# A change to a kernel

A Trainium2 kernel in Tile for eight cores. Each change is traced through the code before it is run; then its result is given, and at the end why.

## The inputs

From the reference program:

~~~python
kernel_name = 'mk_seq_postln_d2_jaxref_r8_374d21'
~~~

The reference program's inputs, by name, type and shape, before any split over the cores:

~~~text
L0_attn_x: bfloat16 [32, 256, 128]
L0_attn_W_qkv: bfloat16 [384, 128]
L0_attn_b_qkv: bfloat16 [384]
L0_attn_W_out: bfloat16 [128, 128]
L0_attn_b_out: bfloat16 [128]
L0_ffn_gate_w: bfloat16 [8, 128]
L0_ffn_w1: bfloat16 [8, 128, 128]
L0_ffn_b1: bfloat16 [8, 128]
L0_ffn_w2: bfloat16 [8, 128, 128]
L0_ffn_b2: bfloat16 [8, 128]
L0_ffn_w3: bfloat16 [8, 128, 128]
L0_ffn_b3: bfloat16 [8, 128]
L0_ffn_sw1: bfloat16 [128, 128]
L0_ffn_sb1: bfloat16 [128]
L0_ffn_sw2: bfloat16 [128, 128]
L0_ffn_sb2: bfloat16 [128]
L0_ffn_sw3: bfloat16 [128, 128]
L0_ffn_sb3: bfloat16 [128]
L1_attn_w_qkv: bfloat16 [128, 384]
L1_attn_b_qkv: bfloat16 [384]
L1_attn_w_out: bfloat16 [128, 128]
L1_attn_b_out: bfloat16 [128]
L1_attn_w_gate: bfloat16 [128, 128]
L1_attn_b_gate: bfloat16 [128]
L1_attn_pos_bias: bfloat16 [44, 16]
L1_ffn_gate_w: bfloat16 [8, 128]
L1_ffn_expert_w: bfloat16 [8, 128, 128]
~~~

## The kernel

This version passes the check below.

~~~python
import numpy as np
import ml_dtypes
import concourse.bass as bass
import concourse.tile as tile
from concourse import mybir
F32 = mybir.dt.float32
BF = mybir.dt.bfloat16
OP = mybir.AluOpType
ACTF = mybir.ActivationFunctionType
AX = mybir.AxisListType
EPS = 1e-5
SLOTS = [4, 3, 2, 1, 0, 8, 6, 16, 12, 32, 24, 64, 48, 128, 96, 192]
PAD = 192
SHIFT, LIM, LOW, TB = (8.0, 20.0), (88.0, 100.0), (24.0, 50.0), 40.0
def input_shard_spec():
    return {"L0_attn_x": (("core_a", "core_b", "hbm"), None, None)}
def _bf(a):
    return np.asarray(a, np.float32).astype(ml_dtypes.bfloat16)
def _host_consts():
    h = np.arange(16)
    slopes = 2.0 ** (-h / 2.0)
    i = np.arange(128)
    T = np.exp(-slopes[None, :, None] * np.abs(i[:, None, None] - i[None, None, :]))
    T[:, 0:2] *= np.exp(TB)
    ident = np.eye(128)
    bones = np.zeros((128, 16))
    bones[np.arange(128), np.arange(128) // 8] = 1.0
    sel = np.zeros((128, 8, 128))
    for e in range(8):
        sel[e, e, :] = 1.0
    n = np.arange(256)
    lo, hi = n < 128, n >= 128
    pat = np.stack([np.where(hi, n - 128, 0), np.where(hi, 1, 0), np.where(lo, 128 - n, 0), np.where(lo, 1, 0)]).astype(np.float64)
    augq = np.zeros((4, 32, 256))
    augq[:, 8:12] = pat
    augq[:, 12:16] = pat
    augk = np.zeros((4, 4, 32, 256))
    r8 = np.sqrt(8.0)
    for g in range(4):
        for j in range(4):
            s = slopes[4 * g + j] * r8
            w = min(4 * g + j, 2) // 2
            cd, tb = r8 * (SHIFT[w] + (TB if w == 0 else 0.0)), r8 * SHIFT[w]
            v = np.stack([np.where(lo, -s, 0), np.where(lo, -tb - s * (128 - n), -cd), np.where(hi, -s, 0), np.where(hi, -tb - s * (n - 128), -cd)])
            vh = _bf(v).astype(np.float64)
            vl = v - vh
            augk[g, j, 8:12] = vh
            augk[g, j, 12:16] = vl
    rows = np.zeros((4, 8, 2, 4, 2, 256))
    rows[:, :, 0] = augq[:, None, 8:16, None, None].transpose(0, 2, 1, 3, 4, 5).reshape(4, 8, 1, 1, 256)
    rows[:, :, 1] = augk[:, :, 8:16].transpose(1, 2, 0, 3)[:, :, :, None]
    spread = np.zeros((128, 128))
    spread[np.arange(32), np.arange(32) // 8 * 32 + 8 + np.arange(32) % 8] = 1.0
    c = np.concatenate([ident, bones, spread, sel.reshape(128, 1024)], axis=1)
    return _bf(c), _bf(T.reshape(128, 2048)), np.eye(128, dtype=np.float32), _bf(rows.reshape(32, 4096)), np.concatenate([np.abs(i[:, None, None] + np.array([0, 128])[None, :, None] - n[None, None, :]).astype(np.float32).reshape(128, 512), np.tile(-slopes * np.sqrt(8.0), (128, 1)).astype(np.float32)], axis=1)
C_ID, C_BO, C_SP, C_SEL, C_END = 0, 128, 144, 272, 1296
def kernel(tc, ins, outs):
    nc = tc.nc
    out = outs[0]
    hc, hT, hI, hR, hD = _host_consts()
    d_c = nc.inline_tensor(hc, name="kc_consts")
    d_T = nc.inline_tensor(hT, name="kc_alibi")
    d_I = nc.inline_tensor(hI, name="kc_ident")
    d_D = nc.inline_tensor(hD, name="kc_dist")
    d_R = nc.inline_tensor(hR, name="kc_rows")
    V, S, P, G = nc.vector, nc.scalar, nc.tensor, nc.gpsimd
    from contextlib import ExitStack
    st = ExitStack()
    with st:
        cp = st.enter_context(tc.sbuf_pool(name="const", bufs=1))
        wp = st.enter_context(tc.sbuf_pool(name="work", bufs=2))
        ps = st.enter_context(tc.psum_pool(name="ps", bufs=1))
        dp = st.enter_context(tc.tile_pool(name="dr", bufs=1, space=bass.MemoryType.DRAM))
        def in_order(i):
            tc.stamp_issue_order_token(i.ins, "act_table")
        BUFS = {"ma": 1, "mb": 1, "s2": 2, "o": 2}
        def bank(tag, shape, dt=F32):
            return ps.tile(shape, dt, tag=tag, bufs=BUFS[tag], name=tag)
        stA = cp.tile([128, 128], BF, name="stA")
        stB = cp.tile([128, 128], BF, name="stB")
        wqe = cp.tile([128, 2, 4, 4, 32], BF, name="wqe")
        stE = cp.tile([128, 128], BF, name="stE")
        stO = cp.tile([128, 128], BF, name="stO")
        zw = cp.tile([128, 512], BF, name="zw")
        V.memset(zw[:], 0.0)
        rt = cp.tile([128, 5, 256], BF, name="rt")
        V.memset(rt[:], 0.0)
        G.memset(stE[:], 0.0)
        G.memset(wqe[:], 0.0)
        G.memset(stO[:], 0.0)
        kM = wp.tile([128, 4, 2, 4, 256], BF, tag="prod", bufs=1, name="kM")
        q_A = wp.tile([128, 4, 2, 256], BF, tag="xsq0", bufs=1, name="q_A")
        q_C = wp.tile([128, 4, 2, 256], BF, tag="xsq1", bufs=1, name="q_C")
        V.memset(kM[:, 0:1], 0.0)
        G.memset(kM[:, 1:2], 0.0)
        V.memset(kM[:, 3:4], 0.0)
        G.memset(stA[:], 0.0)
        G.memset(stB[:], 0.0)
        x_sb = cp.tile([128, 8, 128], BF, name="x_sb")
        xv = ins["L0_attn_x"].rearrange("b (t p) c -> p (b t) c", p=128)
        cc_t = cp.tile([128, C_END], BF, name="cc_t")
        wq_sb = cp.tile([128, 3, 128], BF, name="wq_sb")
        bqkv = ins["L0_attn_b_qkv"]
        b1qkv = ins["L1_attn_b_qkv"]
        LD = nc.sync.dma_start
        sp_order = tc.manual_schedule(engines={mybir.EngineType.SP, mybir.EngineType.Pool, mybir.EngineType.PE, mybir.EngineType.DVE})
        sp_order.__enter__()
        LD(out=wq_sb[:], in_=ins["L0_attn_W_qkv"].rearrange("(k p) i -> p k i", p=128))
        S.dma_start(out=cc_t[:, 0:C_SEL], in_=d_c[:, 0:C_SEL])
        dR = d_R.rearrange("(j r) (k g i m) -> j r k g i m", j=4, k=2, g=4, i=2)
        S.dma_start(out=rt[0:32], in_=d_R.rearrange("r (k i m) -> r k i m", k=8, i=2)[:, 3:8, 0])
        LD(out=x_sb[:, 0:4, :], in_=xv[:, 0:4, :])
        LD(out=stE[4:12, :].rearrange("g (j r) -> g j r", j=4)[:, :, 0:8], in_=bqkv[0:256].rearrange("(g j d) -> g j d", g=8, j=4))
        LD(out=stE[2:4, :], in_=bqkv[0:256].rearrange("(k c) -> k c", k=2))
        LD(out=cc_t[:, C_SEL:C_END], in_=d_c[:, C_SEL:C_END])
        T_sb = cp.tile([128, 16, 128], BF, name="T_sb")
        LD(out=T_sb[:, 0:4], in_=d_T[:, 0:512].rearrange("p (h n) -> p h n", h=4))
        LD(out=stO[1:2, :], in_=bqkv[256:384].unsqueeze(0))
        LD(out=stO[0:1, :], in_=ins["L0_attn_b_out"][:].unsqueeze(0))
        LD(out=x_sb[:, 4:8, :], in_=xv[:, 4:8, :])
        LD(out=T_sb[:, 4:16], in_=d_T[:, 512:2048].rearrange("p (h n) -> p h n", h=12))
        idf = cp.tile([128, 128], F32, name="idf")
        w1_sb = cp.tile([128, 9, 128], BF, name="w1_sb")
        w3_sb = cp.tile([128, 9, 128], BF, name="w3_sb")
        w2_sb = cp.tile([128, 9, 128], BF, name="w2_sb")
        b2a = cp.tile([128, 128], BF, name="b2a")
        pbb = cp.tile([128, 44, 16], BF, name="pbb")
        wqkv1 = cp.tile([128, 384], BF, name="wqkv1")
        wg1 = cp.tile([128, 128], BF, name="wg1")
        wo1 = cp.tile([128, 128], BF, name="wo1")
        ew_sb = cp.tile([128, 8, 128], BF, name="ew_sb")
        vpad = dp.tile([4, PAD + 256, 128], BF, name="vpad")
        cdr = dp.tile([4, 8, 256], BF, name="cdr")
        zt = cp.tile([96, 256], BF, name="zt")
        wo_sb = cp.tile([128, 128], BF, name="wo_sb")
        mhalf = cp.tile([128, 4], F32, name="mhalf")
        def mid_loads():
            LD(out=wo_sb[:], in_=ins["L0_attn_W_out"][:, :])
            LD(out=pbb[:].rearrange("p a h -> p (a h)"), in_=ins["L1_attn_pos_bias"].rearrange("a h -> (a h)").partition_broadcast(128))
        def aug_qC():
            for j in range(4):
                LD(out=q_C[32 * j + 8:32 * j + 16], in_=dR[j][:, 0])
        def late_loads():
            LD(out=stA[2:3, :], in_=ins["L1_attn_b_out"][:].unsqueeze(0))
            LD(out=stA[3:4, :].rearrange("o (d h) -> o d h", d=8), in_=b1qkv[256:384].rearrange("(h d) -> d h", h=16).unsqueeze(0), allow_slow_non_contiguous=True)
            for nm, r, k in [("L0_ffn_b1", 0, 8), ("L0_ffn_sb1", 8, 1), ("L0_ffn_b3", 9, 8), ("L0_ffn_sb3", 17, 1), ("L0_ffn_gate_w", 18, 8), ("L1_ffn_gate_w", 26, 8)]:
                LD(out=stB[r:r + k, :], in_=ins[nm][:].unsqueeze(0) if k == 1 else ins[nm][:, :])
            LD(out=stB[34:36, :], in_=b1qkv[0:256].rearrange("(k c) -> k c", k=2))
            LD(out=stB[36:37, :].rearrange("o (d h) -> o d h", d=8), in_=ins["L1_attn_b_gate"][:].rearrange("(h d) -> d h", h=16).unsqueeze(0), allow_slow_non_contiguous=True)
            G.memset(mhalf[:], -0.5)
            LD(out=idf[:], in_=d_I[:, :])
        def weight_loads():
            G.memset(b2a[:], 0.0)
            for t, a, b in ((w1_sb, "L0_ffn_w1", "L0_ffn_sw1"), (w3_sb, "L0_ffn_w3", "L0_ffn_sw3"), (w2_sb, "L0_ffn_w2", "L0_ffn_sw2")):
                LD(out=t[:, 8, :], in_=ins[b][:, :])
                LD(out=t[:, 0:8, :], in_=ins[a].rearrange("e d i -> d e i"))
            LD(out=b2a[0:8, :], in_=ins["L0_ffn_b2"][:, :])
            LD(out=b2a[8:9, :], in_=ins["L0_ffn_sb2"][:].unsqueeze(0))
            LD(out=wqkv1[:], in_=ins["L1_attn_w_qkv"][:, :])
            LD(out=wg1[:], in_=ins["L1_attn_w_gate"][:, :])
            wov = ins["L1_attn_w_out"].rearrange("(h d) o -> d h o", h=16)
            for d in range(8):
                LD(out=wo1[16 * d:16 * d + 16, :], in_=wov[d])
            LD(out=ew_sb[:], in_=ins["L1_ffn_expert_w"].rearrange("e d c -> d e c"))
            G.memset(zt[:], 0.0)
            for b in range(4):
                LD(out=vpad[b, 0:PAD, :].rearrange("(p r) c -> p (r c)", p=96), in_=zt[:])
        ident = cc_t[:, C_ID:C_ID + 128]
        bones = cc_t[:, C_BO:C_BO + 16]
        sel = cc_t[:, C_SEL:C_SEL + 1024].rearrange("p (e m) -> p e m", e=8)
        def warm(n):
            t = bank("s2", [128, 2, 512])
            for i in range(n):
                P.matmul(t[:, i % 2], lhsT=zw[:, 0:128], rhs=zw[:], start=True, stop=True)
        warm(5)
        pw = bank("ma", [128, 3, 128], BF)
        for k in range(3):
            P.transpose(pw[:, k, :], wq_sb[:, k, :], ident)
        for k in range(2):
            V.tensor_copy(out=wqe[:, k, :, :, 0:8], in_=pw[:, k, :].rearrange("p (g j d) -> p g j d", g=4, j=4))
        wqT = cp.tile([128, 3, 128], BF, name="wqT")
        S.copy(wqT[:], pw[:])
        wvT = wqT[:, 2, :]
        xT = cp.tile([128, 1024], BF, name="xT")
        def load_xT(hf):
            px = bank("ma" if hf else "mb", [128, 4, 128], BF)
            for t in range(4):
                P.transpose(px[:, t, :], x_sb[:, 4 * hf + t, :], ident)
            yield
            V.tensor_copy(out=xT[:, hf * 512:(hf + 1) * 512], in_=px[:].rearrange("p t c -> p (t c)"))
        colA = cp.tile([128, 16], F32, name="colA")
        def bias_mm(dst, row, start, stop=False, lo=0, hi=128):
            P.matmul(dst, lhsT=sel[:, row, :], rhs=(stO if row < 2 else stA)[:, lo:hi], start=start, stop=stop, skip_group_check=True)
        colB = cp.tile([128, 40], F32, name="colB")
        gTb = cp.tile([128, 2, 8], BF, name="gTb")
        bgh = cp.tile([128, 1], F32, name="bgh")
        woT = cp.tile([128, 128], BF, name="woT")
        def woT_prep():
            p3 = bank("mb", [128, 128], BF)
            P.transpose(p3[:], wo_sb[:], ident)
            yield
            V.tensor_copy(out=woT[:], in_=p3[:])
        def late_prep():
            p2 = bank("mb", [128, 128], BF)
            P.transpose(p2[:], stB[:], ident)
            yield
            V.tensor_copy(out=colB[:], in_=p2[:, 0:40])
            V.tensor_copy(out=gTb[:].rearrange("p l e -> p (l e)"), in_=p2[:, 18:34])
            V.tensor_scalar(out=bgh[:], in0=colB[:, 36:37], scalar1=0.5, scalar2=None, op0=OP.mult)
        va = cp.tile([128, 8, 16, 9], BF, name="va")
        G.memset(va[:, :, :, 8:9], 1.0)
        def proj_v(hf):
            t = 4 * hf
            pv = bank("ma" if hf else "o", [128, 4, 128])
            for u in range(4):
                if u == 2:
                    yield
                P.matmul(pv[:, u, :], lhsT=xT[:, (t + u) * 128:(t + u + 1) * 128], rhs=wvT, start=True, stop=False, skip_group_check=True)
                bias_mm(pv[:, u, :], 1, False, True)
            yield
            V.tensor_copy(out=va[:, t:t + 4, :, 0:8], in_=pv[:].rearrange("p t (h d) -> p t h d", h=16))
        PQ, KS = {}, {}
        def proj(g, k):
            t = PQ[g, k] = bank("o" if (g, k) == (0, 0) else "s2" if g == 0 else "mb" if k or g == 3 else "ma", [128, 512])[:]
            P.matmul(t, lhsT=wqe[:, k, g, :, :].rearrange("p j r -> p (j r)"), rhs=xT[:, 0:512], start=True, stop=False)
            P.matmul(t, lhsT=cc_t[:, C_SP:C_SP + 128], rhs=rt[:, k * (g + 1)].unsqueeze(1).to_broadcast([128, 2, 256]), start=False, stop=True)
        def put_q(g):
            V.tensor_scalar(out=q_A[:, g].rearrange("p b n -> p (b n)"), in0=PQ[g, 0], scalar1=colA[:, 4 + g:5 + g], scalar2=None, op0=OP.add)
        def put_k(g):
            KS[g] = wp.tile([128, 2, 256], BF, tag="sl", bufs=4, name="ks")
            V.tensor_scalar(out=KS[g][:].rearrange("p b n -> p (b n)"), in0=PQ[g, 1], scalar1=colA[:, 8 + g:9 + g], scalar2=None, op0=OP.add)
            if g > 1:
                for j in range(4):
                    LD(out=kM[32 * j:32 * j + 32, g, :, j, :], in_=KS[g][32 * j:32 * j + 32])
        def spread_k(eng, g, j, i=slice(0, 2)):
            eng.tensor_copy(out=kM[32 * j:32 * j + 32, g, i, j, :], in_=KS[g][32 * j:32 * j + 32, i])
        qk_dr = dp.tile([2, 128, 2, 2, 256], BF, name="qk_dr")
        SQ = []
        DK = [None, None]
        def dense_mm(hf, k):
            if hf:
                t = bank("mb" if k else "ma", [128, 512])[:]
            else:
                if k == 0:
                    PQ["d"] = bank("s2", [128, 2, 512])
                t = PQ["d"][:, k]
            PQ["d", hf, k] = t
            P.matmul(t, lhsT=wqT[:, k, :], rhs=xT[:, hf * 512:(hf + 1) * 512], start=True, stop=True)
        def dense_put(hf, k):
            if DK[hf] is None:
                DK[hf] = wp.tile([128, 2, 512], BF, tag="dk", bufs=2, name="dk")
            if not SQ:
                SQ.append(wp.tile([128, 2, 3, 512], BF, tag="cB", bufs=2, name="sq"))
            dk = DK[hf]
            if hf:
                V.tensor_scalar(out=dk[:, k, :], in0=PQ["d", hf, k], scalar1=colA[:, 2 + k:3 + k], scalar2=None, op0=OP.add)
            else:
                S.activation(out=dk[:, k, :], in_=PQ["d", hf, k], func=ACTF.Identity, bias=colA[:, 2 + k:3 + k])
            LD(out=qk_dr[hf, :, k].rearrange("c i n -> c (i n)"), in_=dk[:, k])
        def dense_square(hf, k):
            G.tensor_tensor(out=SQ[0][:, hf, k], in0=DK[hf][:, k], in1=DK[hf][:, k], op=OP.mult)
        def dense_cross(hf):
            (V if hf else G).tensor_tensor(out=SQ[0][:, hf, 2], in0=DK[hf][:, 0], in1=DK[hf][:, 1], op=OP.mult)
        def load_qC():
            for j in range(4):
                LD(out=q_C[32 * j:32 * j + 8], in_=qsrc(1, j)[:, 0])
        def qsrc(hf, j):
            return qk_dr[hf].rearrange("(g j d) k i n -> j d k g i n", g=4, j=4)[j]
        def next_keys(i):
            for j in range(4):
                LD(out=kM[32 * j:32 * j + 8, :, i, j, :], in_=qsrc(1, j)[:, 1, :, i])
        def q_of(g, b):
            return q_C[:, g, b - 2] if b >= 2 else q_A[:, g, b]
        flag = cp.tile([1, 1], mybir.dt.int32, name="flag")
        mask = cp.tile([128, 1], mybir.dt.int32, name="mask")
        ones16 = cp.tile([16, 128], BF, name="ones16")
        G.memset(ones16[:], 1.0)
        lims = cp.tile([16, 2], F32, name="lims")
        nbones = cp.tile([128, 16], BF, name="nbones")
        G.tensor_scalar(out=nbones[:], in0=bones, scalar1=-1.0, scalar2=None, op0=OP.mult)
        for sl_, w in ((slice(0, 16), 1), (slice(0, 2), 0)):
            G.memset(lims[sl_, 0:1], 8.0 * LIM[w] ** 2)
            G.memset(lims[sl_, 1:2], 8.0 ** 0.5 * LOW[w])
        at_all = cp.tile([128, 4, 2, 128], BF, name="at_all")
        G.memset(at_all[:], 0.0)
        def bound():
            sq = SQ[0]
            n2 = bank("mb", [128, 8, 3, 16])
            for u in range(8):
                for k in range(3):
                    P.matmul(n2[:, u, k, :], lhsT=sq[:, u // 4, k, (u % 4) * 128:(u % 4) * 128 + 128], rhs=nbones[:] if k == 2 else bones, start=True, stop=True)
            yield
            m2 = wp.tile([128, 3, 16], BF, tag="m2", bufs=1, name="m2")
            V.tensor_reduce(out=m2[:], in_=n2[:].rearrange("p u k h -> p k h u"), axis=AX.X, op=OP.max)
            yield
            pt = bank("mb", [16, 3, 128], BF)
            for k in range(3):
                P.transpose(pt[:, k, :], m2[:, k, :], ident)
            yield
            mm = wp.tile([16, 3], F32, tag="mm", bufs=1, name="mm")
            V.tensor_reduce(out=mm[:], in_=pt[:], axis=AX.X, op=OP.max)
            ok = wp.tile([16, 1], BF, tag="ok", bufs=1, name="ok")
            V.tensor_scalar(out=ok[:], in0=mm[:, 0:1], scalar1=mm[:, 1:2], scalar2=lims[:, 0:1], op0=OP.mult, op1=OP.is_le)
            V.scalar_tensor_tensor(out=ok[:], in0=mm[:, 2:3], scalar=lims[:, 1:2], in1=ok[:], op0=OP.is_le, op1=OP.mult)
            yield
            pc = bank("mb", [128, 1])
            P.matmul(pc[:], lhsT=ones16[:], rhs=ok[:], start=True, stop=True)
            yield
            V.tensor_scalar(out=flag[:], in0=pc[0:1, :], scalar1=15.5, scalar2=None, op0=OP.is_le)
            V.tensor_scalar(out=mask[:], in0=pc[:], scalar1=15.5, scalar2=None, op0=OP.is_ge)
            yield
        def slow_attn():
            r8 = float(8 ** 0.5)
            unsafe = nc.values_load(flag[0:1, 0:1], min_val=0, max_val=1)
            with tc.If(unsafe != 0):
                qkx = wp.tile([8, 2, 2, 256], BF, tag="vs", bufs=6, name="qkx")
                fb = wp.tile([128, 2048], F32, tag="cB", bufs=2, name="fb")
                hb = wp.tile([128, 2048], BF, tag="vs", bufs=6, name="hb")
                dist = fb[:, 0:512].rearrange("p (t m) -> p t m", t=2)
                LD(out=fb[:, 0:528], in_=d_D[:, :])
                with tc.For_i(0, 2, 1) as fh:
                    with tc.For_i(0, 2, 1) as fi:
                        vv = hb[:, 1024:1280].rearrange("p (t h d) -> p t h d", t=2, h=16)
                        V.tensor_copy(out=vv, in_=va[:, bass.ds(fh * 4 + fi * 2, 2), :, 0:8])
                        with tc.For_i(0, 8, 1) as hp:
                            for k in range(2):
                                LD(out=qkx[:, k].unsqueeze(2), in_=qk_dr[bass.ds(fh, 1), bass.ds(hp * 16, 16), k, bass.ds(fi, 1), :].rearrange("a (h d) i n -> d h (a i) n", h=2))
                            for nb in range(2):
                                s = bank("ma", [128, 2, 256])
                                z = fb[:, 528:1040].rearrange("p (j m) -> p j m", j=2)
                                sml = fb[:, 1040:1046]
                                for j in range(2):
                                    P.matmul(s[:, j, :], lhsT=qkx[:, 0, j, nb * 128:nb * 128 + 128], rhs=qkx[:, 1, j, :], start=True, stop=True)
                                for j in range(2):
                                    V.scalar_tensor_tensor(out=z[:, j, :], in0=dist[:, nb, :], scalar=fb[:, bass.ds(hp * 2 + (512 + j), 1)], in1=s[:, j, :], op0=OP.mult, op1=OP.add)
                                V.tensor_reduce(out=sml[:, 0:2], in_=z, axis=AX.X, op=OP.max)
                                V.tensor_scalar(out=sml[:, 2:4], in0=sml[:, 0:2], scalar1=-1.0 / r8, scalar2=None, op0=OP.mult)
                                p = hb[:, 0:512].rearrange("p (j m) -> p j m", j=2)
                                for j in range(2):
                                    in_order(S.activation(out=p[:, j, :], in_=z[:, j, :], func=ACTF.Exp, scale=1.0 / r8, bias=sml[:, 2 + j:3 + j], accum_out=sml[:, 4 + j:5 + j]))
                                pt = bank("mb", [128, 2, 2, 128], BF)
                                for j in range(2):
                                    for mb in range(2):
                                        P.transpose(pt[:, j, mb, :], p[:, j, mb * 128:mb * 128 + 128], ident)
                                pT = hb[:, 512:1024].rearrange("p (j t n) -> p j t n", j=2, t=2)
                                V.tensor_copy(out=pT, in_=pt[:])
                                o = bank("ma", [128, 2, 8])
                                for j in range(2):
                                    for mb in range(2):
                                        P.matmul(o[:, j, :], lhsT=pT[:, j, mb, :], rhs=vv[:, mb, bass.ds(hp * 2 + j, 1), :].rearrange("p a d -> p (a d)"), start=(mb == 0), stop=(mb == 1))
                                V.reciprocal(out=sml[:, 4:6], in_=sml[:, 4:6])
                                V.tensor_tensor(out=hb[:, bass.ds(hp * 16 + (1280 + nb * 128), 16)].rearrange("p (j d) -> p j d", j=2), in0=o[:], in1=sml[:, 4:6].unsqueeze(2).to_broadcast([128, 2, 8]), op=OP.mult)
                        V.tensor_copy(out=at_all[:, bass.ds(fh * 2 + fi, 1)], in_=hb[:, 1280:1536].rearrange("p (a t c) -> p a t c", a=1, t=2))
        x1 = cp.tile([128, 8, 128], F32, name="x1")
        def layer_norm(z, dst, nt, eng, sfx=""):
            stt = wp.tile([128, nt, 6], F32, tag="bnst" + sfx, bufs=1, name="bnst")
            mv = wp.tile([128, nt, 2], F32, tag="bnmv" + sfx, bufs=1, name="bnmv")
            rs = wp.tile([128, nt], F32, tag="rs" + sfx, bufs=1, name="rs")
            for t in range(nt):
                V.bn_stats(out=stt[:, t, :], in_=z[:, t, :])
            for t in range(nt):
                V.bn_aggr(out=mv[:, t, :], in_=stt[:, t, :])
            G.tensor_scalar(out=rs[:], in0=mv[:, :, 1], scalar1=EPS, scalar2=None, op0=OP.add)
            G.tensor_tensor(out=rs[:], in0=rs[:], in1=mhalf[:, 0:nt], op=OP.pow)
            yield
            if "S" in eng:
                nm = wp.tile([128, nt], F32, tag="nm" + sfx, bufs=1, name="nm")
                V.scalar_tensor_tensor(out=nm[:], in0=mv[:, :, 0], scalar=-1.0, in1=rs[:], op0=OP.mult, op1=OP.mult)
            for t in range(nt):
                if eng[t % len(eng)] == "V":
                    V.tensor_scalar(out=dst[:, t, :], in0=z[:, t, :], scalar1=mv[:, t, 0:1], scalar2=rs[:, t:t + 1], op0=OP.subtract, op1=OP.mult)
                else:
                    S.activation(out=dst[:, t, :], in_=z[:, t, :], func=ACTF.Identity, scale=rs[:, t:t + 1], bias=nm[:, t:t + 1])
            yield
        seqg = [(0, 0), (1, 0), (0, 1), (1, 1), (0, 2), (0, 3), (1, 2), (1, 3)] + [(b, g) for b in (2, 3) for g in range(4)]
        pairs = [(b, g, pr) for b, g in seqg for pr in range(2)]
        sq, o_seq = {}, {}
        def scores(n):
            if n >= len(pairs):
                return
            b, g, pr = pairs[n]
            s = sq[n] = bank("s2", [128, 2, 2, 256])
            for mb in range(2):
                for jj in range(2):
                    P.matmul(s[:, jj, mb, :], lhsT=kM[:, g, b % 2, 2 * pr + jj, mb * 128:mb * 128 + 128], rhs=q_of(g, b), start=True, stop=True)
        def values(b, h, o, p):
            for jj in range(2):
                for nb in range(2):
                    for mb in range(2):
                        P.matmul(o[:, nb, h + jj, :], lhsT=p[:, jj, mb, nb * 128:nb * 128 + 128], rhs=va[:, 2 * b + mb, h + jj, :], start=(mb == 0), stop=(mb == 1))
        def attn0_run(hook):
            for n, (b, g, pr) in enumerate(pairs):
                if b not in o_seq:
                    o_seq[b] = bank("o", [128, 2, 16, 9])
                o, s = o_seq[b], sq.pop(n)
                p = wp.tile([128, 2, 2, 256], BF, tag="p", bufs=4, name="p")
                in_order(S.activation(out=p[:], in_=s[:], func=ACTF.Exp, scale=float(8 ** -0.5)))
                h = 4 * g + 2 * pr
                diag = bass.AP(tensor=p[:].tensor, offset=p[:].offset, ap=[p[:].ap[0], [512, 2], [384, 2], [1, 128]])
                V.tensor_tensor(out=diag, in0=diag, in1=T_sb[:, h:h + 2, :].unsqueeze(2).to_broadcast([128, 2, 2, 128]), op=OP.mult)
                scores(n + 2)
                if n:
                    values(*prev)
                prev = (b, h, o, p)
                hook(n)
            values(*prev)
        def attn0_fin(b, idle=0):
            mt = ("ma", "mb")[b % 2]
            o = o_seq[b]
            r = wp.tile([128, 2, 16], F32, tag="rec", name="rec")
            V.reciprocal(out=r[:], in_=o[:, :, :, 8])
            at = wp.tile([128, 2, 16, 8], BF, tag="at", name="at")
            V.tensor_tensor(out=at[:], in0=o[:, :, :, 0:8], in1=r[:].unsqueeze(3).to_broadcast([128, 2, 16, 8]), op=OP.mult)
            for _ in range(1 + idle):
                yield
            V.copy_predicated(out=at_all[:, b].rearrange("p t c -> p (t c)"), mask=mask[:].to_broadcast([128, 256]), data=at[:].rearrange("p t h d -> p (t h d)"))
            yield
            pt = bank(mt, [128, 2, 128], BF)
            for t in range(2):
                P.transpose(pt[:, t, :], at_all[:, b, t], ident)
            yield
            aT = wp.tile([128, 2, 128], BF, tag="aT", name="aT")
            V.tensor_copy(out=aT[:], in_=pt[:])
            yield
            py = bank(mt, [128, 2, 128])
            for t in range(2):
                P.matmul(py[:, t, :], lhsT=aT[:, t, :], rhs=woT[:], start=True, stop=False, skip_group_check=True)
                bias_mm(py[:, t, :], 0, False)
                P.matmul(py[:, t, :], lhsT=ident, rhs=x_sb[:, 2 * b + t, :], start=False, stop=True, skip_group_check=True)
            yield
            ln = layer_norm(py[:], x1[:, 2 * b:2 * b + 2, :], 2, "V", str(b % 2))
            next(ln)
            yield
            yield
            next(ln)
            yield
        cTs = [cp.tile([128, 512], BF, name=f"cT{h}") for h in range(2)]
        def prep_cT():
            for h in range(2):
                G.memset(cTs[h][:], 0.0)
                G.memset(cTs[h][0:9, :], 1.0)
        def router(l, nt, xh, xf, mt, sfx, res):
            def wt(nm, shape, dt=F32):
                return wp.tile(shape, dt, tag=nm + sfx, bufs=1, name=nm)
            pl = bank(mt, [128, nt, 8])
            for t in range(nt):
                tok = slice(t, 256, 2) if l else slice(t * 128, (t + 1) * 128)
                for u, a in ((0, xh), (1, xf)):
                    P.matmul(pl[:, t, :], lhsT=a[:, tok], rhs=gTb[:, l, :], start=(u == 0), stop=(u == 1), skip_group_check=True)
            yield
            if l:
                m8, ex, em = (wt(nm, [128, nt, 8]) for nm in ("m8", "ex", "em"))
                sm, c = wt("sm", [128, nt]), wt("c", [128, nt, 8])
                for t in range(nt):
                    V.max(out=m8[:, t, :], in_=pl[:, t, :])
                V.tensor_tensor(out=ex[:], in0=pl[:], in1=m8[:, :, 0:1].to_broadcast([128, nt, 8]), op=OP.subtract)
                yield
                S.activation(out=ex[:], in_=ex[:], func=ACTF.Exp)
                for t in range(nt):
                    V.scalar_tensor_tensor(out=em[:, t, :], in0=pl[:, t, :], scalar=m8[:, t, 1:2], in1=ex[:, t, :], op0=OP.is_ge, op1=OP.mult, accum_out=sm[:, t:t + 1])
                V.reciprocal(out=sm[:], in_=sm[:])
                V.tensor_tensor(out=c[:], in0=em[:], in1=sm[:].unsqueeze(2).to_broadcast([128, nt, 8]), op=OP.mult)
                res.append(c)
                yield
                return
            lg = wt("lg", [128, nt, 8])
            V.tensor_copy(out=lg[:], in_=pl[:])
            m8 = wt("m8", [128, nt, 8])
            for t in range(nt):
                V.max(out=m8[:, t, :], in_=lg[:, t, :])
            ex = wt("ex", [128, nt, 8])
            V.tensor_tensor(out=ex[:], in0=lg[:], in1=m8[:, :, 0:1].to_broadcast([128, nt, 8]), op=OP.subtract)
            mk = wt("mk", [128, nt, 8])
            V.tensor_tensor(out=mk[:], in0=lg[:], in1=m8[:, :, 1:2].to_broadcast([128, nt, 8]), op=OP.is_ge)
            if res == ["tanh"]:
                res.clear()
                S.activation(out=ex[:], in_=ex[:], func=ACTF.Tanh, scale=0.5)
                dn = wt("dn", [128, nt, 8])
                V.tensor_scalar(out=dn[:], in0=ex[:], scalar1=-1.0, scalar2=1.0, op0=OP.mult, op1=OP.add)
                V.reciprocal(out=dn[:], in_=dn[:])
                V.scalar_tensor_tensor(out=ex[:], in0=ex[:], scalar=1.0, in1=dn[:], op0=OP.add, op1=OP.mult)
            else:
                yield
                yield
                in_order(S.activation(out=ex[:], in_=ex[:], func=ACTF.Exp))
            em = wt("em", [128, nt, 8])
            V.tensor_tensor(out=em[:], in0=ex[:], in1=mk[:], op=OP.mult)
            yield
            sm = wt("sm", [128, nt])
            V.tensor_reduce(out=sm[:], in_=ex[:], axis=AX.X, op=OP.add)
            V.reciprocal(out=sm[:], in_=sm[:])
            c = wt("c", [128, nt, 8], BF)
            V.tensor_tensor(out=c[:], in0=em[:], in1=sm[:].unsqueeze(2).to_broadcast([128, nt, 8]), op=OP.mult)
            res.append(c)
        def c_rows(b, c, mt):
            hf, i = divmod(b, 2)
            pc = bank(mt, [8, 2, 128], BF)
            for t in range(2):
                P.transpose(pc[:, t, :], c[:, t, :], ident)
            yield
            cT, cB, sl_ = cTs[hf], CB[hf], slice(256 * i, 256 * i + 256)
            V.tensor_copy(out=cT[0:8, sl_], in_=pc[:].rearrange("p t c -> p (t c)"))
            nc.sync.dma_start(out=cdr[b], in_=cT[0:8, sl_])
            if i:
                for b_ in (b - 1, b):
                    nc.sync.dma_start(out=cB[:, :, 256 * (b_ % 2):256 * (b_ % 2) + 256], in_=cdr[b_].partition_broadcast(128))
            yield
        def run(g):
            for _ in g:
                pass
        x2 = cp.tile([128, 8, 128], F32, name="x2")
        XB, CB, Y0 = [None, None], [None, None], [None, None]
        def ffn0_pre(b):
            hf, i = divmod(b, 2)
            mt, sfx = ("ma", "mb")[i], "f%d" % i
            if i == 0:
                XB[hf] = wp.tile([128, 512], BF, tag="xb%d" % hf, bufs=1, name="xb")
                CB[hf] = wp.tile([128, 8, 512], BF, tag="cB", bufs=2, name="cB")
            px = bank(mt, [128, 2, 128])
            for t in range(2):
                P.transpose(px[:, t, :], x1[:, 2 * b + t, :], idf[:])
            yield
            xh = XB[hf][:, 256 * i:256 * i + 256]
            (S.copy if b == 3 else V.tensor_copy)(xh, px[:].rearrange("p t c -> p (t c)"))
            xl = wp.tile([128, 256], BF, tag="xl" + sfx, bufs=1, name="xl")
            V.tensor_tensor(out=xl[:], in0=px[:].rearrange("p t c -> p (t c)"), in1=xh, op=OP.subtract)
            yield
            res = ["tanh"] if b >= 2 else []
            yield from router(0, 2, xh, xl[:], mt, sfx, res)
            yield
            yield from c_rows(b, res[0], mt)
        EXPERTS = [8] + list(range(8))
        GG = {}
        def ffn0_up(hf, i):
            e, xb1 = EXPERTS[i], XB[hf]
            hh = bank("s2", [128, 2, 512])
            P.matmul(hh[:, 0], lhsT=w1_sb[:, e, :], rhs=xb1[:], start=True, stop=True)
            P.matmul(hh[:, 1], lhsT=w3_sb[:, e, :], rhs=xb1[:], start=True, stop=True)
            sl = wp.tile([128, 512], BF, tag="sl", bufs=4, name="sl")
            in_order(S.activation(out=sl[:], in_=hh[:, 0], func=ACTF.Silu, bias=colB[:, e:e + 1]))
            gg = GG[hf, i] = wp.tile([128, 512], BF, tag="gg", bufs=8, name="gg")
            h3 = wp.tile([128, 512], BF, tag="h3", bufs=3, name="h3")
            S.activation(out=h3[:], in_=hh[:, 1], func=ACTF.Identity, bias=colB[:, 9 + e:10 + e])
            V.tensor_tensor(out=gg[:], in0=h3[:], in1=sl[:], op=OP.mult)
        def ffn0_down(hf, i):
            e, cT, gg = EXPERTS[i], cTs[hf], GG[hf, i]
            if i == 0:
                Y0[hf] = bank("o", [128, 4, 128])
            y = Y0[hf]
            if e < 8:
                (G if i in (1, 3, 5, 7) else V).tensor_tensor(out=gg[:], in0=gg[:], in1=CB[hf][:, e, :], op=OP.mult)
            for t in range(4):
                P.matmul(y[:, t, :], lhsT=gg[:, t * 128:(t + 1) * 128], rhs=w2_sb[:, e, :], start=(i == 0 and t == 0), stop=False, skip_group_check=True)
            if i == 1:
                for t in range(4):
                    P.matmul(y[:, t, :], lhsT=cT[:, t * 128:(t + 1) * 128], rhs=b2a[:], start=False, stop=False, skip_group_check=True)
            if i == 3:
                for t in range(4):
                    P.matmul(y[:, t, :], lhsT=idf[:], rhs=x1[:, 4 * hf + t, :], start=False, stop=False, skip_group_check=True)
        def ffn0_ln(hf):
            yield from layer_norm(Y0[hf][:], x2[:, 4 * hf:4 * hf + 4, :], 4, "SV", "y")
        Mb = cp.tile([128, 17, 16], BF, name="Mb")
        Wb = cp.tile([128, 17, 16], BF, name="Wb")
        wgp = cp.tile([128, 8, 16], BF, name="wgp")
        wvp = cp.tile([128, 8, 16], BF, name="wvp")
        wo1h = cp.tile([128, 128], BF, name="wo1h")
        ewT = cp.tile([128, 8, 128], BF, name="ewT")
        def l1_prep():
            pv_, tmp = pbb[:], cp.tile([128, 17, 16], F32, name="ptmp")
            wf = cp.tile([128, 17, 16], F32, name="wf")
            df = cp.tile([128, 44, 16], F32, name="df")
            one = [(slice(3, 4), slice(1, 2)), (slice(1, 2), slice(3, 4)), (slice(6, 15, 2), slice(7, 24, 4)), (slice(15, 16), slice(27, 28))]
            two = [(slice(2, 3), slice(5, 6), slice(2, 3)), (slice(0, 1), slice(9, 10), slice(6, 7)), (slice(5, 14, 2), slice(13, 30, 4), slice(10, 27, 4))]
            zt2 = cp.tile([128, 2, 16], F32, name="zt2")
            def far(a):
                return a[:, 32:44, :].rearrange("p (j u) h -> p h j u", u=4)[:, :, :, 1:4]
            def fold(src, dst, op):
                for s_, t_ in one:
                    G.tensor_copy(out=dst[:, s_, :], in_=src[:, t_, :])
                for s_, t_, u_ in two:
                    V.tensor_tensor(out=dst[:, s_, :], in0=src[:, t_, :], in1=src[:, u_, :], op=op)
                yield
                V.tensor_reduce(out=dst[:, 4, :], in_=src.rearrange("p (j u) h -> p h j u", u=4)[:, :, :, 0], axis=AX.X, op=op)
                yield
                V.tensor_reduce(out=zt2[:, 0, :], in_=far(src), axis=AX.XY, op=op)
                V.tensor_reduce(out=zt2[:, 1, :], in_=src[:, 30:32, :].rearrange("p i h -> p h i"), axis=AX.X, op=op)
                V.tensor_tensor(out=dst[:, 16, :], in0=zt2[:, 0, :], in1=zt2[:, 1, :], op=op)
                yield
            yield from fold(pv_, tmp[:], OP.max)
            G.memset(df[:], 0.0)
            for s_, t_, u_ in two:
                for w_ in (t_, u_):
                    G.tensor_tensor(out=df[:, w_, :], in0=pv_[:, w_, :], in1=tmp[:, s_, :], op=OP.subtract)
            G.tensor_tensor(out=df[:, 0:41:4, :], in0=pv_[:, 0:41:4, :], in1=tmp[:, 4:5, :].to_broadcast([128, 11, 16]), op=OP.subtract)
            G.tensor_tensor(out=df[:, 30:32, :], in0=pv_[:, 30:32, :], in1=tmp[:, 16:17, :].to_broadcast([128, 2, 16]), op=OP.subtract)
            for j in range(3):
                sl3 = slice(33 + 4 * j, 36 + 4 * j)
                G.tensor_tensor(out=df[:, sl3, :], in0=pv_[:, sl3, :], in1=tmp[:, 16:17, :].to_broadcast([128, 3, 16]), op=OP.subtract)
            yield
            yield
            in_order(S.activation(out=df[:], in_=df[:], func=ACTF.Exp))
            yield
            yield from fold(df[:], wf[:], OP.add)
            yield
            G.tensor_copy(out=wgp[:], in_=wg1[:].rearrange("p (h d) -> p d h", h=16))
            G.tensor_copy(out=wvp[:], in_=wqkv1[:, 256:384].rearrange("p (h d) -> p d h", h=16))
            G.tensor_scalar(out=wo1h[:], in0=wo1[:], scalar1=0.5, scalar2=None, op0=OP.mult)
            G.tensor_copy(out=Mb[:], in_=tmp[:])
            G.tensor_copy(out=Wb[:], in_=wf[:])
            yield
        def ew_prep():
            for q in range(2):
                pe = bank("mb", [128, 4, 128], BF)
                for e in range(4):
                    P.transpose(pe[:, e, :], ew_sb[:, 4 * q + e, :], ident)
                S.copy(ewT[:, 4 * q:4 * q + 4, :], pe[:])
                yield
        kp = [cp.tile([128, 2, PAD + 256], BF, name=f"kp{i}") for i in range(2)]
        for i in range(2):
            G.memset(kp[i][:, :, 0:PAD], 0.0)
        A1 = [None, None]
        GA = [None, None]
        def attn1_pre(hf):
            px = bank("ma", [128, 4, 128])
            for t in range(4):
                P.transpose(px[:, t, :], x2[:, 4 * hf + t, :], idf[:])
            x2T = wp.tile([128, 512], BF, tag="x2T", name="x2T")
            S.copy(x2T[:], px[:].rearrange("p t c -> p (t c)"))
            yield
            pv = bank("mb", [128, 4, 128])
            for t in range(4):
                P.matmul(pv[:, t, :], lhsT=x2T[:, t * 128:(t + 1) * 128], rhs=wvp[:].rearrange("p d h -> p (d h)"), start=True, stop=False, skip_group_check=True)
                bias_mm(pv[:, t, :], 3, False, True)
            v1 = wp.tile([128, 4, 128], BF, tag="v1", name="v1")
            S.copy(v1[:], pv[:])
            vs = [wp.tile([128, 16, 128], BF, tag="vs", bufs=6, name="vs") for _ in range(4)]
            for i in range(2):
                b = 2 * hf + i
                nc.sync.dma_start(out=vpad[b, PAD:PAD + 256, :].rearrange("(t p) c -> p t c", p=128), in_=v1[:, 2 * i:2 * i + 2, :])
            for i in range(2):
                b = 2 * hf + i
                for t in range(2):
                    r0 = PAD + t * 128
                    nc.sync.dma_start(out=vs[2 * i + t][:, 0:5, :], in_=bass.AP(tensor=vpad[:].tensor, offset=vpad[b, r0 - 4, :].offset, ap=[[128, 128], [1, 640]]))
                    for sl_ in range(5, 15, 2):
                        a_, b_ = SLOTS[sl_], SLOTS[sl_ + 1]
                        src = bass.AP(tensor=vpad[:].tensor, offset=vpad[b, r0 - a_, :].offset, ap=[[128, 128], [(a_ - b_) * 128, 2], [1, 128]])
                        nc.sync.dma_start(out=vs[2 * i + t][:, sl_:sl_ + 2, :], in_=src)
                    nc.sync.dma_start(out=vs[2 * i + t][:, 15, :], in_=vpad[b, r0 - 192:r0 - 64, :])
            yield
            pq = bank("ma", [128, 512])
            P.matmul(pq[:], lhsT=wqkv1[:, 0:128], rhs=x2T[:], start=True, stop=True)
            q1 = wp.tile([128, 2, 256], BF, tag="q1", name="q1")
            V.tensor_scalar(out=q1[:].rearrange("p b n -> p (b n)"), in0=pq[:], scalar1=colB[:, 34:35], scalar2=float(8 ** -0.5), op0=OP.add, op1=OP.mult)
            pk = bank("mb", [128, 512])
            P.matmul(pk[:], lhsT=wqkv1[:, 128:256], rhs=x2T[:], start=True, stop=True)
            S.activation(out=kp[hf][:, :, PAD:], in_=pk[:].rearrange("p (b n) -> p b n", b=2), func=ACTF.Identity, bias=colB[:, 35:36])
            yield
            prod = wp.tile([128, 16, 2, 256], BF, tag="prod", bufs=1, name="prod")
            kt = kp[hf]
            def pr_mul(eng, s_, n):
                step = 0 if n == 1 else SLOTS[s_] - SLOTS[s_ + 1]
                w = PAD + 256
                k_ap = bass.AP(tensor=kt[:].tensor, offset=kt[:, :, PAD - SLOTS[s_]:].offset, ap=[kt[:].ap[0], [step, n], [w, 2], [1, 256]])
                eng.tensor_tensor(out=prod[:, s_:s_ + n], in0=q1[:].unsqueeze(1).to_broadcast([128, n, 2, 256]), in1=k_ap, op=OP.mult)
            A1[hf] = (vs, prod, x2T)
            pr_mul(G, 13, 2)
            pr_mul(V, 0, 5)
            yield
            for s_ in (5, 7, 9, 11):
                pr_mul(V, s_, 2)
                yield
            pr_mul(V, 15, 1)
            yield
        TG = [None, None]
        def gate1(hf):
            pg = bank("ma", [128, 512])
            P.matmul(pg[:], lhsT=wgp[:].rearrange("p d h -> p (d h)"), rhs=A1[hf][2][:], start=True, stop=True)
            TG[hf] = wp.tile([128, 512], BF, tag="tg", name="tg")
            S.activation(out=TG[hf][:], in_=pg[:], func=ACTF.Tanh, scale=0.5, bias=bgh[:])
            yield
        every = cp.tile([128, 4, 8, 256], BF, name="every")
        OF = [cp.tile([128, 2, 128], BF, name=f"of{q}") for q in range(4)]
        def late(q):
            hf, i = divmod(q, 2)
            vs, prod, _ = A1[hf]
            mt, sfx = ("ma", "mb")[i], "q%d" % i
            def wt(nm, shape, dt=F32):
                return wp.tile(shape, dt, tag=nm + sfx, bufs=1, name=nm)
            sc = bank("s2", [128, 2, 512])
            scv = sc[:, :, 0:272].rearrange("p t (o h) -> p t o h", o=17)
            for t in range(2):
                P.matmul(sc[:, t, 0:272], lhsT=ident, rhs=Mb[:].rearrange("p o h -> p (o h)"), start=True, stop=False, skip_group_check=True)
                for s_ in range(16):
                    P.matmul(sc[:, t, s_ * 16:s_ * 16 + 16], lhsT=prod[:, s_, i, t * 128:(t + 1) * 128], rhs=bones, start=False, stop=False, skip_group_check=True)
            nmx = wt("nmx", [128, 2, 16], BF)
            V.tensor_reduce(out=nmx[:], in_=scv.rearrange("p t o h -> p t h o"), axis=AX.X, op=OP.max, negate=True)
            yield
            for t in range(2):
                P.matmul(sc[:, t, 0:272], lhsT=ident, rhs=nmx[:, t:t + 1, :].to_broadcast([128, 17, 16]), start=False, stop=True, skip_group_check=True)
            e1 = wt("e1", [128, 2, 17, 16], BF)
            in_order(S.activation(out=e1[:], in_=scv, func=ACTF.Exp))
            yield
            V.tensor_tensor(out=e1[:], in0=e1[:], in1=Wb[:].unsqueeze(1).to_broadcast([128, 2, 17, 16]), op=OP.mult)
            for t in range(2):
                for s_ in range(17):
                    P.matmul(sc[:, t, 272:288], lhsT=ident, rhs=e1[:, t, s_, :], start=False, stop=(s_ == 16), skip_group_check=True)
            yield
            rc = wt("arc", [128, 2, 16], BF)
            with nc.allow_low_precision(reason="bf16 probabilities"):
                V.reciprocal(out=rc[:], in_=sc[:, :, 272:288])
            V.tensor_tensor(out=e1[:, :, 0:16, :], in0=e1[:, :, 0:16, :], in1=rc[:].unsqueeze(2).to_broadcast([128, 2, 16, 16]), op=OP.mult)
            gat = bank("o", [128, 2, 128])
            for t in range(2):
                u = 2 * i + t
                pvt = wp.tile([128, 16, 8, 16], BF, tag="pvt", bufs=2, name="pvt")
                for eng, sl_ in ((G, slice(12, 16)), (V, slice(0, 12))):
                    n = sl_.stop - sl_.start
                    eng.tensor_tensor(out=pvt[:, sl_], in0=vs[u][:, sl_].rearrange("p o (d h) -> p o d h", d=8), in1=e1[:, t, sl_, :].unsqueeze(2).to_broadcast([128, n, 8, 16]), op=OP.mult)
                for s_ in range(16):
                    P.matmul(gat[:, t, :], lhsT=pvt[:, s_].rearrange("p d h -> p (d h)"), rhs=ident, start=(s_ == 0), stop=(s_ == 15))
                yield
            gd = wt("gd", [128, 256], BF)
            V.scalar_tensor_tensor(out=gd[:], in0=TG[hf][:, i * 256:(i + 1) * 256], scalar=1.0, in1=gat[:].rearrange("p t c -> p (t c)"), op0=OP.add, op1=OP.mult)
            py = bank(mt, [128, 2, 128])
            for t in range(2):
                P.matmul(py[:, t, :], lhsT=idf[:], rhs=x2[:, 2 * q + t, :], start=True, stop=False, skip_group_check=True)
                bias_mm(py[:, t, :], 2, False)
                P.matmul(py[:, t, :], lhsT=gd[:, t * 128:(t + 1) * 128], rhs=wo1h[:], start=False, stop=True, skip_group_check=True)
            yield
            x3 = wt("x3", [128, 2, 128])
            yield from layer_norm(py[:], x3, 2, "V", sfx)
            px = bank(mt, [128, 2, 128])
            for t in range(2):
                P.transpose(px[:, t, :], x3[:, t, :], idf[:])
            xh, xl = wt("xh", [128, 256], BF), wt("xl", [128, 256], BF)
            S.copy(xh[:], px[:].rearrange("p t c -> p (t c)"))
            V.tensor_tensor(out=xl[:], in0=px[:].rearrange("p t c -> p (t c)"), in1=xh[:], op=OP.subtract)
            yield
            res = []
            rt_ = router(1, 2, xh, xl, mt, sfx, res)
            next(rt_)
            ye = [bank("s2", [128, 2, 4, 128]) for _ in range(2)]
            for t in range(2):
                for w in range(2):
                    P.matmul(ye[t][:, w], lhsT=xh[:, t:256:2], rhs=ewT[:, 4 * w:4 * w + 4, :], start=True, stop=True)
            y = bank("o", [128, 2, 128])
            for t in range(2):
                for u, a in ((0, xh), (1, xl)):
                    P.matmul(y[:, t, :], lhsT=a[:, t:256:2], rhs=ident, start=(t == 0 and u == 0), stop=False, skip_group_check=True)
            yield from rt_
            c = res[0]
            yw = wt("xs", [128, 2, 8, 128], BF)
            for t in range(2):
                n = 4 if t else 8
                yt = ye[t][:].rearrange("p w e c -> p (w e) c")
                V.tensor_tensor(out=yw[:, t, 0:n], in0=yt[:, 0:n], in1=c[:, t, 0:n].unsqueeze(2).to_broadcast([128, n, 128]), op=OP.mult)
                for e in range(n, 8):
                    S.mul(yw[:, t, e], yt[:, e], c[:, t, e:e + 1])
                for e in range(8):
                    P.matmul(y[:, t, :], lhsT=ident, rhs=yw[:, t, e, :], start=False, stop=(e == 7), skip_group_check=True)
                yield
            yield from layer_norm(y[:], OF[q], 2, "V", sfx)
        def gather_all():
            ov = out.rearrange("(r q) n c -> q r (n c)", q=4)
            with tc.collective(replica_groups=[list(range(8))], shared_outs=[every[:]], sems=4) as cc:
                for q in range(4):
                    cc.remote_dma_broadcast_einops(every[:, q], OF[q][:].rearrange("p t c -> p (t c)"), remote_sem=cc.sems[q], repeat="R p f -> S p R f")
                for q in range(4):
                    cc.wait_inc(cc.sems[q], 16, acquire=[every[:, q]])
                    nc.sync.dma_start(out=ov[q].rearrange("r (p f) -> p r f", p=128), in_=every[:, q])
        def merge(jobs):
            done, active, steps = set(), {}, {}
            while len(done) < len(jobs):
                for nm, mk, after, *pace in jobs:
                    if nm in done:
                        continue
                    if nm not in active:
                        if not all(a in done or (k and steps.get(a, 0) >= k) for a, k in after):
                            continue
                        active[nm] = mk()
                    for _ in range(pace[0] if pace else 1):
                        steps[nm] = steps.get(nm, 0) + 1
                        try:
                            next(active[nm])
                        except StopIteration:
                            done.add(nm)
                            break
        def seq(*gs):
            for g in gs:
                yield from g
        def ffn0_steps(hf):
            lag = 1 if hf else 5
            for i in range(9 + lag):
                if i < 9:
                    ffn0_up(hf, i)
                if i >= lag:
                    ffn0_down(hf, i - lag)
                yield
        fin = [seq(attn0_fin(b, (0, 0, 0, 0)[b]), ffn0_pre(b)) for b in range(4)]
        l1p = l1_prep()
        closed = set()
        def then_mark(k):
            yield from fin[k]
            closed.add(k)
        def once_marked(k, g):
            while k not in closed:
                yield
            yield from g
        def once(f):
            f()
            yield
        load0 = load_xT(0)
        next(load0)
        pst = bank("o", [128, 128], BF)
        P.transpose(pst[:], stE[:], ident)
        S.copy(colA[:], pst[:, 0:16])
        run(load0)
        warm(1)
        proj(0, 1)
        proj(0, 0)
        for j in range(2):
            r = slice(32 * j, 32 * j + 32)
            S.activation(out=kM[r, 0, 0, j, :], in_=PQ[0, 1][r, 0:256], func=ACTF.Identity, bias=colA[r, 8:9])
        put_q(0)
        put_k(0)
        for j in (2, 3):
            spread_k(V, 0, j)
        for j in (0, 1):
            spread_k(V, 0, j, slice(1, 2))
        dense_mm(0, 0)
        dense_mm(0, 1)
        dense_put(0, 0)
        dense_put(0, 1)
        proj(1, 1)
        proj(1, 0)
        G.memset(kM[:, 2:3], 0.0)
        G.memset(q_C[:], 0.0)
        mid_loads()
        late_loads()
        run(proj_v(0))
        scores(0)
        scores(1)
        put_k(1)
        for j in range(4):
            spread_k((V, V, G, G)[j], 1, j)
        def opening():
            for fs in (
                (lambda: put_q(1), lambda: proj(2, 1), lambda: dense_square(0, 0)),
                (lambda: put_k(2), lambda: proj(2, 0), lambda: dense_square(0, 1)),
                (lambda: put_q(2), lambda: proj(3, 1), lambda: dense_cross(0)),
                (lambda: put_k(3), lambda: next(load1)),
                (lambda: next(load1, None), lambda: proj(3, 0), aug_qC),
                (lambda: put_q(3), lambda: dense_mm(1, 0)),
                (lambda: dense_put(1, 0), lambda: dense_square(1, 0), lambda: dense_mm(1, 1)),
                (lambda: dense_put(1, 1), lambda: dense_square(1, 1)),
                (load_qC, lambda: dense_cross(1)),
            ):
                for f in fs:
                    f()
                yield
        load1 = load_xT(1)
        chains = [(0, opening()), (10, once(lambda: next_keys(0))), (14, once(lambda: next_keys(1))), (15, once(weight_loads)), (8, proj_v(1)), (4, once(prep_cT)), (9, bound()),
                  (11, woT_prep()), (15, once(slow_attn)), (14, then_mark(0)), (17, then_mark(1)), (16, late_prep()), (26, once_marked(0, fin[2]))]
        l1_at = (13, 14, 15, 16, 22, 23)
        def hook(n):
            if n in l1_at:
                next(l1p)
            for s_, g in chains:
                if s_ <= n:
                    next(g, None)
        attn0_run(hook)
        run(l1p)
        sp_order.__exit__(None, None, None)
        merge([("c%d" % i, (lambda g=g: g), ()) for i, (_, g) in enumerate(chains)] + [("fin3", lambda: once_marked(1, fin[3]), ())])
        merge([
            ("f0", lambda: ffn0_steps(0), ()),
            ("ew", lambda: ew_prep(), (("f0", 0),)),
            ("f1", lambda: ffn0_steps(1), (("f0", 0),)),
            ("a0", lambda: seq(ffn0_ln(0), attn1_pre(0)), (("f0", 0),)),
            ("g0", lambda: gate1(0), (("a0", 0), ("f1", 0))),
            ("s0", lambda: late(0), (("g0", 0),)),
            ("a1", lambda: seq(ffn0_ln(1), attn1_pre(1), gate1(1)), (("f1", 0),), 3),
            ("s1", lambda: late(1), (("s0", 3),)),
            ("s2", lambda: late(2), (("a1", 0), ("s1", 4))),
            ("s3", lambda: late(3), (("a1", 0), ("s2", 2))),
        ])
        gather_all()
~~~

## The check

Each version is built for the chip and then run in the instruction-level simulator with its race detector on. The run must end, and the outputs must be finite and agree with the reference within bounds. A version can fail by a data race, a semaphore race, a deadlock, NaN or inf, wrong values, a read of memory that it has not written, or a refusal by the build. The simulator fills memory that was never written with NaN and refuses most reads of bytes that still belong to an earlier tile. Tile gives a tile its slot at its first write; tiles of one tag take their slots in the order in which the code first writes them, while other ready work may be reordered; a deadlock over slots is found when the kernel is built.

## Change 1, to the kernel above

~~~diff
--- before.py
+++ after.py
@@ -882,7 +882,7 @@
             ("s0", lambda: late(0), (("g0", 0),)),
             ("a1", lambda: seq(ffn0_ln(1), attn1_pre(1), gate1(1)), (("f1", 0),), 3),
             ("s1", lambda: late(1), (("s0", 3),)),
-            ("s2", lambda: late(2), (("a1", 0), ("s1", 4))),
+            ("s2", lambda: late(2), (("a1", 0), ("s1", 2))),
             ("s3", lambda: late(3), (("a1", 0), ("s2", 2))),
         ])
         gather_all()
~~~

### Trace

1. The diff has one hunk. In the last `merge` list, job `s2` (`late(2)`) now waits for 2 steps of `s1` instead of 4. No shape, index or semaphore changes. It shifts the code order of `late(2)`, and through `("s2", 2)` also of `late(3)`, against `late(0)` and `late(1)`. The tags touched are the shared PSUM tags `s2`, `o`, `ma`, `mb`, and the `bufs=1` tags with suffix `q0` or `q1`.

2. Start rounds. Let f0 finish in round R. f1 yields 10 times and finishes in R+10. a0 yields 2+9 times and finishes in R+11. g0 takes R+11 and R+12. s0 makes step 1 in R+12, so step 3 falls in R+14, and s1 makes step 1 in R+14. a1 starts in R+10 at pace 3 with 12 yields, so it finishes in R+14. With the new threshold, s1 step 2 and s2 step 1 both fall in R+15, and s2 step 2 and s3 step 1 in R+16. In round R+14+k the steps are s0: 3+k, s1: 1+k, s2: k, s3: k-1. Before the change s2 stood at k-2 and s3 at k-3. So s1's lead over s3 falls from 4 to 2, and s0's lead over s2 from 5 to 3.

3. Steps of `late`: 1 `sc`, `nmx`; 2 `e1`; 3 the sums; 4 and 5 `gat`; 6 `gd`, `py = bank(mt, ...)`; 7 statistics of `layer_norm`; 8 its `V.tensor_scalar`, which reads `py` and writes `x3`; 9 `px = bank(mt, ...)` and transposes of `x3`; 10 `pl`, `ye`, `y`; 11 `c`; 12 and 13 `yw`; 14 and 15 the second norm.

4. Tag `s2`, two slots. s2's `sc` at k=1 follows s0's `rc` read (step 4, k=1, s0 earlier in the round). s3's `sc` at k=2 needs s1's slot, read last at s1 step 4, k=3, later in the code. Does s1's step 4 need anything of s3? It needs s1's own `e1` and sums, so `sc` is freed and s3 merely waits. That crossing closes.

5. Tag `o`. s2's `gat` (k=4) follows s0's `gd` (k=3); s3's `gat` (k=5) follows s1's `gd` in the same round. s2's `y` (k=10) must wait for s0's `y`, read last at step 15, k=12. s0's second norm shares `bnstq0` with s2's first, which ends at step 8, k=8, before s2 needs `y`. That is a wait without a return edge.

6. Tag `ma`, one slot, for s0 and s2 (lead 3). s0 `px` is written at step 9, k=6, and s2 `py` at step 6, k=6, with s0 first in the round. s0 `pl` (k=7) waits for s2 `py`, which is freed by s2's step 8. That step writes s2's `x3`, tag `x3q0`, whose previous tile was last read by s0's `px` transposes at k=6, already ahead in the tag order. This closes.

7. Tag `mb`, one slot, for s1 and s3 (lead 2). s1 `py`: step 6, k=5, last read step 8, k=7. s3 `py`: step 6, k=7, later in that round. s1 `px`: step 9, k=8. So the first writes in tag `mb` run s1 `py`, s3 `py`, s1 `px`. Can s3 `py` be released before s1 `px` exists? Its last readers are `V.tensor_scalar(out=dst[:, t, :], in0=z[:, t, :], ...)` at s3 step 8, k=9, whose `dst` is s3's `x3`.

8. `x3 = wt("x3", [128, 2, 128])` has tag `x3q1` and `bufs=1`. s1's `x3` was first written at step 8, k=7, and is read by `P.transpose(px[:, t, :], x3[:, t, :], idf[:])` at s1 step 9. Those transposes write s1's `px`, which needs the `mb` slot.

9. The circle: s1 `px` waits for s3 `py` to leave `mb`; s3 `py` leaves only after s3's normalisation; that waits for slot `x3q1`; the slot is freed only by s1's transposes into `px`. Reordering of ready work cannot help, since first writes within a tag keep code order. With the old lead of 4, s1 `px` (step 9) and `pl` (step 10) preceded s3 `py` (step 6) in the code, and `x3q1` was already drained, so the circle was absent.

10. Remaining places: `gather_all` and its semaphores are unchanged, and no operand, size or value is altered. Tile generates the waits for the moved accesses, so no unordered access follows from the move.

11. Weighing: the crossings in `s2`, `o` and `ma` only wait. The pair `mb` and `x3q1` between `late(1)` and `late(3)` is a closed cycle on every schedule, found while slots are assigned at build. The forecast is a deadlock.

Verdict before the run: it deadlocks (chance of passing: 4 in 100).

### Result

The version deadlocked.

~~~text
concourse.bass_interp.DeadlockException: Deadlock detected!
Tile mb_2399 (needed by I-2400, InstMatmult from kernel.py::735) is waiting for a slot of tag 'mb' (without tag= or offset=, a tile's tag is its name) of pool 'ps' (bufs=1); all of that tag's slots are held by mb_2387.
Tile x3_2408 (needed by I-2459, InstTensorScalarPtr from kernel.py::371) is waiting for a slot of tag 'x3q1' of pool 'work' (bufs=1); all of that tag's slots are held by x3_2311.
If the tiles on a line above must be live at the same time, raise bufs= for their tag or give some of them another tag.
Core 0, ins I-2401, InstMatmult from kernel.py::735 deadlocked waiting for instruction I-2400, InstMatmult from kernel.py::735 to start in instruction I-2401
Core 0, ins I-2404, InstTensorCopy from kernel.py::737 deadlocked waiting for instruction I-2401, InstMatmult from kernel.py::735 to complete in instruction I-2404
Core 0, ins I-2404, InstTensorCopy from kernel.py::737 deadlocked waiting for instruction I-2400, InstMatmult from kernel.py::735 to complete in instruction I-2404
Core 0, ins I-2405, InstTensorTensor from kernel.py::738 deadlocked waiting for instruction I-2401, InstMatmult from kernel.py::735 to complete in instruction I-2405
Core 0, ins I-2405, InstTensorTensor from kernel.py::738 deadlocked waiting for instruction I-2400, InstMatmult from kernel.py::735 to complete in instruction I-2405
Core 0, ins I-2405, InstTensorTensor from kernel.py::738 deadlocked waiting for instruction I-2404, InstTensorCopy from kernel.py::737 to complete in instruction I-2405
Core 0, ins I-2429, InstMatmult from kernel.py::449 deadlocked waiting for instruction I-2404, InstTensorCopy from kernel.py::737 to complete in instruction I-2429
Core 0, ins I-2429, InstMatmult from kernel.py::449 deadlocked waiting for instruction I-2400, InstMatmult from kernel.py::735 to start in instruction I-2429
[cut]
~~~

## Trying a fix

Steps 7 to 9 hold: `mb_2399` is `late(1)`'s `px`, blocked by `late(3)`'s `py`, `mb_2387`; `x3_2408`, needed by I-2459, waits for `late(1)`'s `x3_2311`. A repair must restore s1's four-step lead over s3. Delaying only `s3` does so without SBUF and keeps `("s1", 2)`.

~~~diff
--- before.py
+++ after.py
@@ -884,5 +884,5 @@
             ("s1", lambda: late(1), (("s0", 3),)),
             ("s2", lambda: late(2), (("a1", 0), ("s1", 2))),
-            ("s3", lambda: late(3), (("a1", 0), ("s2", 2))),
+            ("s3", lambda: late(3), (("a1", 0), ("s2", 4))),
         ])
         gather_all()
~~~

With s3 at k-3, tag `mb` is written as s1 `py`, `px`, `pl`, then s3 `py`, so `x3q1` drains first. New orders are those around s2, among them: s0 `pl` waits for s2 step 8, and s2 `y` for s0 step 15. Neither leads back. The slot of `sc` in s3 and `gat` in s3 also free without `ye` or s1's `y`. No space or count changes, so a pass is likely; an unseen crossing is the remaining risk. Chance of passing: 91 in 100.

The patched version passed the check.

The run confirms that the circle over `mb` and `x3q1` is gone; the patched version was not run on a chip. The patch cures the fault and keeps `late(2)` two rounds early, but gives up the earlier start of `late(3)`. "must restore s1's four-step lead" is false: by the code a lead of 3 puts `px` first, and a second `x3q1` slot would open the circle; neither was run.

## Why change 1 failed

The deciding rule comes from the check's statement: tiles of one tag are first written in code order, so ready work of `late(1)` cannot overtake a tile of `late(3)` that stands earlier in its tag. Lead 4 protected these lines before the change: `px` came one merge round before the later `py`. The patched threshold `("s2", 4)` brings that distance back.

On a chip. The build stops while the instructions are being ordered, so no program exists and nothing reaches a chip.

The trace in hindsight. The forecast was right, by the real cause; steps 7 to 9 decided it. The tag list in step 1 is incomplete: it omits `pvt`, two slots that every `late` shares; the order of its first writes is unchanged, in the patched version too, and no wait on it is printed. The leads in step 2 (4 to 2, 5 to 3) and the list in step 3 recount correctly.

Step 4 tests only `sc`, although `ye` also takes both slots of tag `s2`. In the patched version the second `ye` of `late(0)`, at k=7, comes before step 4 of `late(3)` in the same round, which frees `sc`; that is a wait without a return edge. The wait on `ma` in step 6 stays in the patched version, since the lead of s0 over s2 is still 3, and the passing run agrees that it closes.

To carry over. When a change alters how far one generator runs ahead of another that shares its tags, list the first writes of each tag in merge order, then check that, where the tag has no other slot left, a tile placed between two of the leader's tiles can be released without a slot that only the leader's later tile would free.
